# A change to a kernel

A Trainium2 kernel in raw Bass. Each change is traced through the code before it is run; then its result is given, and at the end why.

## The inputs

From the reference program:

~~~python
kernel_name = 'mk_flamingo_gated_d1_seqx_r4_173a1c'
~~~

The reference program's inputs, by name, type and shape:

~~~text
x: float32 [2, 1024, 256]
ctx_1024: float32 [2, 154, 256]
mask_BxS2_bf1: bool [2, 154]
g_xattn: float32 [1]
g_ffn: float32 [1]
L0_xattn_Wq: float32 [256, 256]
L0_xattn_bq: float32 [256]
L0_xattn_Wk: float32 [256, 256]
L0_xattn_bk: float32 [256]
L0_xattn_Wv: float32 [256, 256]
L0_xattn_bv: float32 [256]
L0_xattn_Wo: float32 [256, 256]
L0_xattn_bo: float32 [256]
L0_ffn_Wg: float32 [256, 8]
L0_ffn_W1: float32 [8, 256, 1024]
L0_ffn_b1: float32 [8, 1024]
L0_ffn_W2: float32 [8, 1024, 256]
L0_ffn_b2: float32 [8, 256]
~~~

## The kernel

This version passes the check below. Parts that the changes do not touch are left out, as marked.

~~~python
from contextlib import ExitStack
import concourse.bass as bass
import numpy as np
from concourse import mybir
P = 128
F32, F16, I32, U8 = mybir.dt.float32, mybir.dt.float16, mybir.dt.int32, mybir.dt.uint8
ALU = mybir.AluOpType
ACT = mybir.ActivationFunctionType
AX_X = mybir.AxisListType.X
N_HEADS = 16
TOP_K = 2
EPS = 1e-5
# ... lines 13 to 15 left out
def build(nc, x, ctx, mask, g_xattn, g_ffn, wq, bq, wk, bk, wv, bv, wo, bo, wg, w1, b1, w2, b2, out):
    B, L, D = x.shape
    S = ctx.shape[1]
    E = wg.shape[1]
    F = w1.shape[2]
    N = B * L
    T = N // P
    HD = D // N_HEADS
    VC = 32
    B2_ROWS = 33
    KC = D // P
    NPAIR = N_HEADS // 2
    UT = TILES_PER_UNIT * P
    U = N // UT
    UNITS_PER_BATCH = L // UT
    S2 = S - P
    SP = P + 32
    FC = F // P
    NT = (N * TOP_K + E * (P - 1)) // P
    TAB = (NT + 7) // 8 * 8
    W_CHUNK = 1024
    W_SCALE = 64.0
# ... lines 38 to 41 left out
    ROW_ONE = 96
# ... lines 43 to 46 left out
    x_t = x.rearrange("b l d -> (b l) d").rearrange("(t p) d -> p t d", p=P)
# ... lines 48 to 51 left out
    with es:
        def sb(name, shape, dt=F32):
            return es.enter_context(nc.sbuf_tensor(name, shape, dt))
        def sem(name):
            return es.enter_context(nc.semaphore(name))
# ... lines 57 to 59 left out
        bias_q, bias_o = sb("bias_q", [P, KC]), sb("bias_o", [P, D])
        gates, tanh_g = sb("gates", [P, 2]), sb("tanh_g", [P, 2])
        wg_sb = sb("wg_sb", [P, KC, E])
        b2x, b2_rows = sb("b2x", [B2_ROWS, E, D * 2], U8), sb("b2_rows", [B2_ROWS, P], F16)
        ident, pad_mask = sb("ident", [P, P]), sb("pad_mask", [P, 1])
# ... lines 65 to 68 left out
        W_stage = [sb(f"W_stage{i}", [P, W_CHUNK]) for i in range(2)]
        with ExitStack() as es_setup:
            outer, es = es, es_setup
            X_early = sb("X_early", [P, 4, D])
            b2_stage = sb("b2_stage", [B2_ROWS, E * D])
            sb("W2_early_place", [P, 27136 - 12288 - 1024], U8)
            ctx_a, ctx_b = sb("ctx_a", [P, B, D]), sb("ctx_b", [S2, B, D])
            W_nat = sb("W_nat", [P, 4, KC, D])
            WT_kv = sb("WT_kv", [P, 2, KC, D])
            ctxT = sb("ctxT", [P, KC, B, SP])
            ctxT_late = sb("ctxT_late", [P, KC, B, 4, SP - P])
            b1_nat = sb("b1_nat", [E * FC, P])
            bias_k, bias_v, bias_v_pad = sb("bias_k", [P, KC]), sb("bias_v", [P, D]), sb("bias_v_pad", [P, D])
            stats1 = sb("stats1", [P, T, 6])
            var1, newton1, half_bits1 = sb("var1", [P, T]), sb("newton1", [P, T]), sb("half_bits1", [P, T], I32)
            mask_u8, mask_f = sb("mask_u8", [P, B * S], U8), sb("mask_f", [P, B * S])
            mask_h = sb("mask_h", [P, B * S], F16)
            kf = sb("kf", [P, B, KC, S])
            kh, kl = sb("kh", [P, B, KC, S], F16), sb("kl", [P, B, KC, S], F16)
            v_a = [sb("v_a0", [P, N_HEADS, VC])]
            v_b = [sb("v_b0", [P, 4, 4, VC])]
# ... lines 90 to 92 left out
        with ExitStack() as es_attn:
            outer, es = es, es_attn
            WT_qo = sb("WT_qo", [P, 2, KC, D])
            kst = sb("kst", [P, B, NPAIR, 2, SP], F16)
# ... lines 97 to 100 left out
            qst = [sb(f"qst{i}", [P, NPAIR, UT], F16) for i in range(3)]
# ... lines 102 to 116 left out
        with ExitStack() as es_route:
            outer, es = es, es_route
            before = sb("before", [P, P], F16)
# ... lines 120 to 127 left out
            chosen16 = sb("chosen16", [P, T * E], F16)
# ... lines 129 to 142 left out
        xh, xl = ([sb(f"{n}{i}", [P, KC * P], F16) for i in range(3)] for n in ("xh", "xl"))
        h32 = [sb(f"h32_{i}", [P, FC // 2 * P]) for i in range(4)]
        hh, hl = ([sb(f"{n}{i}", [P, FC // 2 * P], F16) for i in range(4)] for n in ("hh", "hl"))
        y_sb = [sb(f"y_sb{i}", [P, D]) for i in range(3)]
        bank = [es.enter_context(nc.psum_tensor(f"bank{i}", [P, 512], F32)) for i in range(8)]
        XT_BANKS, Y_BANKS, H_BANKS = bank[4:6], bank[6:8], bank[0:4]
# ... lines 149 to 155 stand in the diff
        ctx_turned, ctxT0_made, ctxT1_made = sem("ctx_turned"), sem("ctxT0_made"), sem("ctxT1_made")
        w_turned, wT_made, b1_turned, b1_made = sem("w_turned"), sem("wT_made"), sem("b1_turned"), sem("b1_made")
        kv_filled, kv_made, mask_made = sem("kv_filled"), sem("kv_made"), sem("mask_made")
        kst_sp_landed, kst_pool_landed = sem("kst_sp_landed"), sem("kst_pool_landed")
        v_made, ctx_late_made, kst_late_made = sem("v_made"), sem("ctx_late_made"), sem("kst_late_made")
        bo_gated = sem("bo_gated")
        dve_step = sem("dve_step")
        ln1_done, x_biased = sem("ln1_done"), sem("x_biased")
        pv_evac = sem("pv_evac")
        a_filled, a_evac, q_filled, q_high, q_free = sem("a_filled"), sem("a_evac"), sem("q_filled"), sem("q_high"), sem("q_free")
        qst_landed = [sem(f"qst_landed{i}") for i in range(3)]
        max_landed = [sem(f"max_landed{i}") for i in range(3)]
        s1_filled, rowmax_done, negmax_done = sem("s1_filled"), sem("rowmax_done"), sem("negmax_done")
        s2_filled, exp_done, pv_done = sem("s2_filled"), sem("exp_done"), sem("pv_done")
        x2_done, ln2_done = sem("x2_done"), sem("ln2_done")
# ... lines 171 to 177 stand in the diff
        gathered = [sem(f"gathered{i}") for i in range(3)]
        xt_filled, xh_made, xl_made = sem("xt_filled"), sem("xh_made"), sem("xl_made")
        h_filled, gelu_done, hh_made, hl_made = sem("h_filled"), sem("gelu_done"), sem("hh_made"), sem("hl_made")
        h_used, y_made, scattered = sem("h_used"), sem("y_made"), sem("scattered")
        def x_unit(u):
            return X_early[:, 2 * u:2 * u + 2, :] if u < 2 else X_late[:, 2 * u - 4:2 * u - 2, :]
        ITEMS = NPAIR + 2
        FRAMES = range(U + 2)
        def live(u):
            return 0 <= u < U
        A_USES = [("xT", 0), ("xT", 1), ("maxT", 0), ("xT", 2)]
        A_USES += [(k, u + d) for u in FRAMES for k, d in (("xn2T", -2), ("outT", -1), ("attnT", -1), ("maxT", 1), ("xT", 3)) if live(u + d)]
        Q_USES = [("q", 0), ("q", 1), ("q", 2)]
        Q_USES += [(k, u + d) for u in FRAMES for k, d in (("logits", -2), ("outT", -1), ("wo", -1), ("q", 3)) if live(u + d)]
# ... lines 192 to 198 stand in the diff
                  for e in range(E) for k in range(KC)]
        chunks += [(w2[e, k * P:(k + 4) * P, :].rearrange("(c p) d -> p c d", p=P),
                    *(W2[:, v, e, k * D * 2:(k + 4) * D * 2].bitcast(F16) for v in range(2)))
                   for e in range(E) for k in range(0, FC, 4)]
        SETUP_CHUNKS = 4
# ... lines 204 to 210 stand in the diff
            for r in rs:
# ... lines 212 to 219 stand in the diff
        def send_query_low(engine, v):
            for r in range(4):
                engine.dma_start(qst[v % 3][32:64, r:NPAIR:4, :],
                                 ql[32 * r:32 * r + 32, :, :]).then_inc(qst_landed[v % 3], 16)
        block = es.enter_context(nc.Block())
        @block.sync
# ... lines 226 to 242 stand in the diff
                    sp.dma_start(qst[v % 3][ROW_MAX:ROWS, :, j * P:(j + 1) * P],
                                 negmaxT[16 * j:16 * j + 16, :].unsqueeze(1).broadcast_to([16, NPAIR, P])
                                 ).then_inc(max_landed[v % 3], 16)
            def send_query(v):
                sp.wait_ge(q_high, v + 1)
                if v >= 3:
                    sp.wait_ge(s2_filled, ITEMS * (v - 2))
                send_query_high(sp, v)
                sp.wait_ge(q_free, q_nth["q", v])
                send_query_low(sp, v)
# ... lines 253 to 255 left out
            for u in FRAMES:
                if live(u + 1):
                    send_maxima(u + 1)
                if live(u - 1):
                    v = u - 1
                    sp.wait_ge(ln2_done, v + 1)
                    sp.dma_start(xn2_t[:, 2 * v:2 * v + 2, :], xn2[:, :, :]).then_inc(xn2_stored, 16)
                    sp.dma_start(out_t[:, 2 * v:2 * v + 2, :], x_unit(v)).then_inc(x2_stored, 16)
                    if v == 0:
                        sp.dma_start(out[N:N + P, :], X_early[:, 0, :]).then_inc(x2_stored, 16)
                if live(u + 3):
                    send_query(u + 3)
            sp.wait_ge(x2_stored, 16 * (U + 1))
        @block.gpsimd
        def _(pool):
            nc.gpsimd.memset(ident[:, :], 0.0).then_inc(ident_zeroed, 1)
            nc.gpsimd.memset(pad_mask[:, :], 1.0).then_inc(ident_zeroed, 1)
            pool.wait_ge(ident_zeroed, 2)
            nc.gpsimd.affine_select(out=ident[:, :], in_=ident[:, :], compare_op=ALU.not_equal, fill=1.0, base=0,
                                    pattern=[[-1, P]], channel_multiplier=1).then_inc(consts_made, 1)
            for j in range(4):
                pool.wait_ge(consts_made, j + 1)
                part = pad_mask[32 * j:32 * j + 32, :]
# ... lines 279 to 281 left out
            for b in range(B):
                nc.gpsimd.memset(kst[:, b, :, :, :], 0.0).then_inc(kst_zeroed, 1)
            pool.wait_ge(kst_zeroed, B)
            for b in range(B):
                sel = kst[ROW_ONE:ROW_ONE + 32, b, :, :, 0:S].rearrange("p n a s -> p (n a) s")
                nc.gpsimd.affine_select(out=sel, in_=sel, compare_op=ALU.not_equal, fill=1.0, base=-1,
                                        pattern=[[-1, N_HEADS], [0, S]], channel_multiplier=1).then_inc(select_made, 1)
            def load(n):
                src = chunks[n][0]
                dst = W_stage[n % 2][:, :]
# ... lines 292 to 315 stand in the diff
            nc.gpsimd.memset(ones[:, :], 1.0).then_inc(consts2_made, 1)
            nc.gpsimd.memset(before[:, :], 1.0).then_inc(consts2_made, 1)
            nc.gpsimd.memset(lower[:, :, :], 1.0).then_inc(consts2_made, 1)
# ... lines 319 to 343 left out
            pool.wait_ge(x2_stored, 16 * (U + 1))
            for t in range(NT):
                if t + 5 < NT:
# ... lines 347 to 373 stand in the diff
                    act.wait_ge(q_filled, q_nth["outT", v - 1])
                nc.scalar.activation(outT[:, n, :], PV_BANKS[n][:, :], ACT.Copy).then_inc(pv_evac, 1)
            def evacuate_x(v):
# ... lines 377 to 379 left out
                nc.scalar.activation(xnT[:, :, :].rearrange("p c t -> p (c t)"), A_BANK[:, :], ACT.Copy).then_inc(a_evac, 1)
            def query_high(v):
# ... lines 382 to 384 left out
                for c in range(KC):
                    ins = nc.scalar.activation(qh[:, c, :], Q_BANK[:, c * UT:(c + 1) * UT], ACT.Identity, bias=bias_q[:, c:c + 1])
                ins.then_inc(q_high, 1)
            def evacuate_maxima(v):
                act.wait_ge(a_filled, a_nth["maxT", v])
                if v >= 1:
                    act.wait_ge(max_landed[(v - 1) % 3], MAX_PER_USE * ((v - 1) // 3 + 1))
# ... lines 392 to 430 stand in the diff
                        g = ITEMS * u + i
                        act.wait_ge(s2_filled, g + 1)
                        if g >= 3:
# ... lines 434 to 439 stand in the diff
                        v = u - 2
                        act.wait_ge(a_filled, a_nth["xn2T", v])
                        act.wait_ge(q_filled, q_nth["wo", v])
                        nc.scalar.activation(xn2T[:, :, :, :].rearrange("p j c t -> p (j c t)"), A_BANK[:, :], ACT.Copy).then_inc(a_evac, 1)
                    if i == 4 and live(u - 1):
# ... lines 445 to 448 left out
                        nc.scalar.activation(attnT[:, :, :, :].rearrange("p j c t -> p (j c t)"), A_BANK[:, :], ACT.Copy).then_inc(a_evac, 1)
# ... lines 450 to 457 left out
                    if i in W_SLOTS[u]:
                        weights_high(SETUP_CHUNKS + w_steps.index((u, i)))
            act.wait_ge(q_free, len(Q_USES))
            act.wait_ge(xn2_stored, 16 * U)
            nc.scalar.activation(exp_z[:, :, :], Z[:, :, :], ACT.Exp, scale=-1.0).then_inc(exp_z_made, 1)
            def to_high(t):
# ... lines 464 to 466 left out
                nc.scalar.activation(xh[t % 3][:, :], XT_BANKS[t % 2][:, 0:KC * P], ACT.Copy).then_inc(xh_made, 1)
# ... lines 468 to 470 left out
            def gelu(s):
# ... lines 472 to 480 left out
                for m in range(FC // 2):
                    ins = nc.scalar.activation(h32[s % 4][:, m * P:(m + 1) * P], H_BANKS[s % 4][:, m * P:(m + 1) * P],
                                               ACT.Gelu_apprx_tanh, scale=1.0 / W_SCALE, bias=biases[m])
# ... lines 484 to 494 left out
        def _(dve):
            steps = [0]
            def step(ins):
# ... lines 498 to 512 stand in the diff
                step(ins)
                for j in range(2 * len(src)):
                    ins = nc.vector.bn_aggr(mv[:, j, :], stats[:, j, :])
                step(ins)
                step(nc.vector.tensor_scalar(var[:, :], mv[:, :, 1], EPS, None, ALU.add))
                step(nc.vector.tensor_scalar(half_bits[:, :], var[:, :].bitcast(I32), 1, None, ALU.logical_shift_right))
                nc.vector.tensor_scalar(var[:, :], var[:, :], -0.5, None, ALU.mult)
                step(nc.vector.tensor_scalar(rstd[:, :].bitcast(I32), half_bits[:, :], -1, RSQRT_MAGIC, ALU.mult, ALU.add))
            def refine_rstd(times, var, rstd, newton):
                for _ in range(times):
                    step(nc.vector.tensor_tensor(newton[:, :], rstd[:, :], rstd[:, :], ALU.mult))
                    step(nc.vector.tensor_tensor(newton[:, :], newton[:, :], var[:, :], ALU.mult))
                    step(nc.vector.scalar_tensor_tensor(out=rstd[:, :], in0=newton[:, :], scalar=1.5, in1=rstd[:, :], op0=ALU.add, op1=ALU.mult))
            def normalise(dst, src, mv, rstd):
                for j in range(2):
                    ins = nc.vector.tensor_scalar(dst[:, j, :], src[:, j, :], mv[:, j, 0:1], rstd[:, j:j + 1], ALU.subtract, ALU.mult)
                return ins
            def layernorm1(v):
                if v >= 1:
                    dve.wait_ge(q_filled, q_nth["q", v - 1])
                normalise(xn, x_unit(v), mv1[:, 2 * v:2 * v + 2, :], rstd1[:, 2 * v:2 * v + 2]).then_inc(ln1_done, 1)
# ... lines 534 to 538 left out
            def first_norm(units):
                for u in units:
                    dve.wait_ge(x_loaded[u], 16)
                tiles = slice(2 * units[0], 2 * units[-1] + 2)
                row_moments([x_unit(u) for u in units], stats1[:, tiles, :], mv1[:, tiles, :], var1[:, tiles], rstd1[:, tiles], half_bits1[:, tiles])
                refine_rstd(3, var1[:, tiles], rstd1[:, tiles], newton1[:, tiles])
            def query_low(v):
                dve.wait_ge(q_high, v + 1)
                if v >= 1:
                    dve.wait_ge(qst_landed[(v - 1) % 3], QST_PER_USE * ((v - 1) // 3 + 1))
                for c in range(KC):
                    ins = nc.vector.scalar_tensor_tensor(out=ql[:, c, :], in0=Q_BANK[:, c * UT:(c + 1) * UT], scalar=bias_q[:, c:c + 1],
                                                         in1=qh[:, c, :], op0=ALU.add, op1=ALU.subtract)
                ins.then_inc(q_free, 1)
            def reduce_maxima(v, n):
                g = 2 * NPAIR * v + n
                dve.wait_ge(s1_filled, g + 1)
                nc.vector.reduce_max(rowmax[:, 2 * n:2 * n + 2],
                                     S1_BANKS[g % 2][:, 0:2 * S].rearrange("p (a s) -> p a s", a=2),
                                     AX_X).then_inc(rowmax_done, 1)
            def negate_maxima(v):
                dve.wait_ge(rowmax_done, 2 * NPAIR * (v + 1))
                if v >= 1:
                    dve.wait_ge(a_filled, a_nth["maxT", v - 1])
                nc.vector.tensor_scalar(negmax[:, :], rowmax[:, :], -1.0, None, ALU.mult).then_inc(negmax_done, 1)
            def weights_low(n):
                if n == E * KC:
                    dve.wait_ge(kst_late_made, 1)
                if n == len(chunks) - 4:
                    dve.wait_ge(pv_done, ITEMS * UNITS_PER_BATCH)
                dve.wait_ge(w_high, n + 1)
# ... lines 570 to 581 stand in the diff
                                                    scalar=bias_k[:, c:c + 1], in1=mask_f[:, :].rearrange("p (b s) -> p b s", b=B),
                                                    op0=ALU.add, op1=ALU.mult))
                nc.vector.tensor_copy(kh[:, :, c, :], kf[:, :, c, :]).then_inc(kv_made, 1)
                dve.wait_ge(kv_made, 2 * c + 1)
                nc.vector.tensor_tensor(kl[:, :, c, :], kf[:, :, c, :], kh[:, :, c, :], ALU.subtract).then_inc(kv_made, 1)
            row = slice(ROW_ONE, ROW_ONE + 1)
            nc.vector.tensor_scalar(mask_h[row, :], mask_f[row, :], -MASK_ADDEND, MASK_ADDEND, ALU.mult, ALU.add).then_inc(mask_row_made, 1)
            dve.wait_ge(ctxT0_made, 1)
            dve.wait_ge(ctxT1_made, 1)
            nc.vector.tensor_copy(ctxT_late[:, :, :, :, :].rearrange("p k b j s -> p (k b) j s"),
# ... lines 592 to 609 stand in the diff
                                              bias_v[:, :].rearrange("p (h d) -> p h d", h=N_HEADS), ALU.add)
            ins.then_inc(v_made, 1)
            dve.wait_ge(kv_filled, 4)
            for b in range(B):
                for j in range(4):
                    rows = slice(32 * j, 32 * j + 32)
                    ins = nc.vector.scalar_tensor_tensor(
                        out=v_b[b][rows, :, j, 0:HD],
                        in0=V_BANKS[1][rows, b * D:(b + 1) * D].rearrange("p (q j d) -> p q j d", q=4, j=4)[:, :, j, :],
                        scalar=pad_mask[rows, 0:1],
# ... lines 620 to 650 stand in the diff
                        nc.vector.memset(b2_rows[0:1, :], 1.0)
                        nc.vector.memset(b2_rows[last, :], 1.0)
                        dve.wait_ge(b2_high, 1)
                        nc.vector.scalar_tensor_tensor(out=b2_low, in0=b2_stage[last, :], scalar=W_SCALE, in1=b2_low,
                                                       op0=ALU.mult, op1=ALU.subtract).then_inc(b2_made, 1)
# ... lines 656 to 659 left out
                    if i == 3 and live(u + 1):
                        negate_maxima(u + 1)
# ... lines 662 to 669 left out
                    if i == 4 and live(u + 3):
                        layernorm1(u + 3)
                    if i == 5 and live(u - 1):
                        v = u - 1
                        dve.wait_ge(q_filled, q_nth["wo", v])
                        dve.wait_ge(x_biased, v + 1)
                        unit = x_unit(v).rearrange("p j d -> p (j d)")
                        nc.vector.scalar_tensor_tensor(out=unit, in0=Q_BANK[:, :], scalar=tanh_g[:, 0:1], in1=unit,
                                                       op0=ALU.mult, op1=ALU.add).then_inc(q_free, 1)
                        dve.wait_ge(q_free, q_nth["wo", v])
# ... lines 680 to 682 left out
                    if i == 7 and live(u - 1):
# ... lines 684 to 686 left out
                        normalise(xn2, x_unit(v), mv, rstd).then_inc(ln2_done, 1)
# ... lines 688 to 704 left out
            nc.vector.tensor_scalar(chosen16[:, :], rank[:, :], float(TOP_K), None, ALU.is_lt).then_inc(chosen_made, 1)
# ... lines 706 to 730 left out
            for n in range(0, M, PLACES):
                nc.vector.tensor_tensor(at_place[:, n:n + PLACES, :], place_f[:, n:n + PLACES].unsqueeze(2).broadcast_to([P, PLACES, P]),
                                        iota_slot[:, :].unsqueeze(1).broadcast_to([P, PLACES, P]), ALU.is_equal).then_inc(at_place_made, 1)
# ... lines 734 to 742 left out
            nc.vector.scalar_tensor_tensor(out=scatter_tab[:, :], in0=empty[:, :], scalar=spare_row[:, 0:1], in1=token_m1[:, :],
                                           op0=ALU.mult, op1=ALU.add).then_inc(tables_made, 1)
            def to_low(t):
                dve.wait_ge(xh_made, t + 1)
                nc.vector.tensor_tensor(xl[t % 3][:, :], XT_BANKS[t % 2][:, 0:KC * P], xh[t % 3][:, :], ALU.subtract).then_inc(xl_made, 1)
            def split_h(s):
# ... lines 749 to 753 left out
                nc.vector.tensor_tensor(hl[s % 4][:, :], h32[s % 4][:, :], hh[s % 4][:, :], ALU.subtract).then_inc(hl_made, 1)
            def weigh_y(t):
# ... lines 756 to 758 left out
                nc.vector.tensor_scalar(y_sb[t % 3][:, :], Y_BANKS[t % 2][:, 0:D], gate_tab[:, t:t + 1], None, ALU.mult).then_inc(y_made, 1)
# ... lines 760 to 769 left out
        def _(pe):
            pe.wait_ge(consts_made, 1)
            pe.wait_ge(ctx_loaded, 32)
            for b in range(B):
# ... lines 774 to 776 left out
                ins.then_inc(ctx_turned, 1)
# ... lines 778 to 782 left out
            pe.wait_ge(wk_loaded, 16)
            turn_weights(1, bank[2])
            pe.wait_ge(wq_loaded, 16)
            turn_weights(0, bank[3])
            pe.wait_ge(ctxT0_made, 1)
            pe.wait_ge(ctxT1_made, 1)
# ... lines 789 to 802 left out
            def softmax_v(g):
# ... lines 804 to 811 left out
                for a in range(2):
                    rhs = probs[:, g % 3, a, :]
                    if kind == "pair":
                        q, j = divmod(2 * n + a, 4)
                        dst, lhs = PV_BANKS[q // 2][VC * j:VC * (j + 1), q % 2 * UT:(q % 2 + 1) * UT], v_a[b][:, 2 * n + a, :]
                    else:
                        dst, lhs = PV_BANKS[n][:, a * UT:(a + 1) * UT], v_b[b][:, 2 * n + a, :, :].rearrange("p j c -> p (j c)")
                    ins = nc.tensor.matmul(dst, lhs, rhs, start=(i % 5 == 0 and a == 0), stop=(i % 5 == 4), skip_group_check=True)
                ins.then_inc(pv_done, 1)
            def max_scores(v, n):
                b = v // UNITS_PER_BATCH
                g = 2 * NPAIR * v + n
                j, p = divmod(n, NPAIR)
# ... lines 825 to 832 stand in the diff
                    pe.wait_ge(rowmax_done, g - 1)
                nc.tensor.matmul(S1_BANKS[g % 2][:, 0:2 * S].rearrange("p (a s) -> p a s", a=2), qst[v % 3][0:ROW_MAX, p, j * P:(j + 1) * P],
                                 kst[0:ROW_MAX, b, p, :, 0:S], start=True, stop=True).then_inc(s1_filled, 1)
            def turn_values(j, dst):
                for q in range(4):
                    ins = nc.tensor.transpose(dst[:, q * P:(q + 1) * P], outT[:, q // 2, q % 2 * UT + j * P:q % 2 * UT + (j + 1) * P], ident[:, :])
                return ins
            def turn_x(v):
                a_use("xT", v)
                pe.wait_ge(ln1_done, v + 1)
                for c in range(KC):
                    for j in range(2):
                        ins = nc.tensor.transpose(A_BANK[:, c * UT + j * P:c * UT + (j + 1) * P], xn[:, j, c * P:(c + 1) * P], ident[:, :])
# ... lines 846 to 853 left out
            def turn_maxima(v):
                a_use("maxT", v)
                pe.wait_ge(negmax_done, v + 1)
                nc.tensor.transpose(A_BANK[0:2 * N_HEADS, 0:P], negmax[:, :], ident[:, :]).then_inc(a_filled, 1)
# ... lines 858 to 860 left out
            pe.wait_ge(wv_loaded, 16)
            turn_weights(2, bank[0])
            pe.wait_ge(wo_loaded, 16)
# ... lines 864 to 870 stand in the diff
            ins.then_inc(kv_filled, 1)
            pe.wait_ge(ctx_late_made, 1)
            for b in range(B):
                for k in range(KC):
# ... lines 875 to 885 stand in the diff
                max_scores(1, n)
            for u in FRAMES:
                for i in range(ITEMS):
                    if i == 0 and live(u - 1):
                        softmax_v(ITEMS * u - 1)
                    if live(u):
# ... lines 892 to 903 left out
                        if kind == "pair":
                            for a in range(2):
                                ins = nc.tensor.matmul(dst[:, a * UT:(a + 1) * UT], kst[0:ROWS, b, n, a, 0:P], qst[u % 3][0:ROWS, n, :],
# ... lines 907 to 1005 left out
            def layer1(t, m, weights):
# ... lines 1007 to 1018 left out
                if m % (FC // 2) == FC // 2 - 1:
                    ins.then_inc(h_filled, 1)
            def layer2(t, m, both, row):
                s = 2 * t + m // (FC // 2)
                if m == 0 and t >= 2:
                    pe.wait_ge(y_made, t - 1)
                if m % (FC // 2) == 0:
# ... lines 1026 to 1030 left out
                nc.tensor.matmul(y, hh[s % 4][:, cut], both[0], start=False, stop=False)
                nc.tensor.matmul(y, hh[s % 4][:, cut], both[1], start=False, stop=False)
                ins = nc.tensor.matmul(y, hl[s % 4][:, cut], both[0], start=False, stop=(m == FC - 1))
                if m % (FC // 2) == FC // 2 - 1:
# ... lines 1035 to 1041 stand in the diff
            for s in range(2 * NT + LEAD):
                if s % 2 == 0 and s < 2 * NT:
                    expert[s // 2] = pe.snap(pe_expert[s // 2], min_val=0, max_val=E - 1)
                for m in range(FC // 2 * (s % 2), FC // 2 * (s % 2 + 1)):
                    t, m2 = s // 2, (m + FC // 2) % FC
# ... lines 1047 to 1060 left out
_INS = ["x", "ctx_1024", "mask_BxS2_bf1", "g_xattn", "g_ffn", "L0_xattn_Wq", "L0_xattn_bq", "L0_xattn_Wk", "L0_xattn_bk",
        "L0_xattn_Wv", "L0_xattn_bv", "L0_xattn_Wo", "L0_xattn_bo", "L0_ffn_Wg", "L0_ffn_W1", "L0_ffn_b1", "L0_ffn_W2", "L0_ffn_b2"]
def kernel(**inputs):
# ... lines 1064 to 1075 left out
    B, L, D = inputs["x"].shape
# ... lines 1077 to 1080 left out
~~~

## The check

Each version is built for the chip and then run in the instruction-level simulator with its race detector on. The run must end, and the outputs must be finite and agree with the reference within bounds. A version can fail by a data race, a semaphore race, a deadlock, NaN or inf, wrong values, a read of memory that it has not written, or a refusal by the build. The simulator fills memory that was never written with NaN and refuses most reads of bytes that still belong to an earlier tile.

## Change 1, to the kernel above

~~~diff
--- before.py
+++ after.py
@@ -149,7 +149,7 @@
         K_BANKS, V_BANKS = bank[6:8], (bank[3], bank[2])
         S2_BANKS, PV_BANKS, A_BANK, Q_BANK, S1_BANKS = bank[0:2], bank[2:4], bank[4], bank[5], bank[6:8]
         x_loaded = [sem(f"x_loaded{u}") for u in range(U)]
-        ctx_loaded, bias_loaded = sem("ctx_loaded"), sem("bias_loaded")
+        ctx_loaded, mask_loaded, kq_bias_loaded, bias_loaded = (sem(n) for n in ("ctx_loaded", "mask_loaded", "kq_bias_loaded", "bias_loaded"))
         wk_loaded, wq_loaded, wv_loaded, wo_loaded = (sem(f"{n}_loaded") for n in ("wk", "wq", "wv", "wo"))
         kst_zeroed, ident_zeroed, consts_made, select_made = sem("kst_zeroed"), sem("ident_zeroed"), sem("consts_made"), sem("select_made")
         mask_row_made, mask_row_landed, tanh_made = sem("mask_row_made"), sem("mask_row_landed"), sem("tanh_made")
@@ -171,7 +171,7 @@
         xn2_stored = sem("xn2_stored")
         consts2_made = sem("consts2_made")
         w_staged, w_used, w_ready = [sem("w_staged0"), sem("w_staged1")], sem("w_used"), sem("w_ready")
-        w_high = sem("w_high")
+        w_high, w_setup_ready = sem("w_high"), sem("w_setup_ready")
         exp_z_made, chosen_made, ranked = sem("exp_z_made"), sem("chosen_made"), sem("ranked")
         at_place_made, tab_filled, tables_made = sem("at_place_made"), sem("tab_filled"), sem("tables_made")
         b2_zeroed, b2_loaded, b2_high, b2_made, x2_stored = sem("b2_zeroed"), sem("b2_loaded"), sem("b2_high"), sem("b2_made"), sem("x2_stored")
@@ -192,7 +192,7 @@
         a_nth = {use: n + 1 for n, use in enumerate(A_USES)}
         q_nth = {use: n + 1 for n, use in enumerate(Q_USES)}
         QST_PER_USE, MAX_PER_USE = 12 * 16, 2 * 16
-        KST_LANDED = 16 * 12
+        KST_SP, KST_POOL = 16 * 8, 16 * 16
         def item_heads(i):
             return ("pair", i - 1 - i // 5) if i % 5 else ("late", i // 5)
         chunks = [(w1[e, k * P:(k + 1) * P, :], *(W1[:, v, e, k * F * 2:(k + 1) * F * 2].bitcast(F16) for v in range(2)))
@@ -204,7 +204,7 @@
         W_SLOTS = {u: ((0, 3, 7), (0, 3, 6, 8))[u % 2] if u < U else () for u in FRAMES}
         w_steps = [(u, i) for u in FRAMES for i in W_SLOTS[u]]
         assert len(w_steps) == len(chunks) - SETUP_CHUNKS
-        bias_at = {0: 0, **{SETUP_CHUNKS + w_steps.index((u - 1, W_SLOTS[u - 1][0])): u for u in range(1, U)}}
+        bias_at = {SETUP_CHUNKS - 1: 0, **{SETUP_CHUNKS + w_steps.index((u - 1, W_SLOTS[u - 1][0])): u for u in range(1, U)}}
         def max_items(u, i):
             return [(u + 1, NPAIR + 2 * i + k) for k in range(2)] if i < 4 else [(u + 2, 2 * (i - 6) + k) for k in range(2)] if i >= 6 else []
         def stack_keys(engine, grp, src, rs, landed):
@@ -212,8 +212,8 @@
                 row = 32 * grp + 16 * (r % 2)
                 engine.dma_start(kst[row:row + 16, :, r // 2:NPAIR:4, r % 2, 0:S],
                                  src[16 * r:16 * r + 16, :, :, :].rearrange("p b c s -> p (b c) s")).then_inc(landed, 16)
-        def send_query_high(engine, v):
-            for grp in (0, 2):
+        def send_query_high(engine, v, groups=(0, 2)):
+            for grp in groups:
                 for r in range(4):
                     engine.dma_start(qst[v % 3][32 * grp:32 * grp + 32, r:NPAIR:4, :],
                                      qh[32 * r:32 * r + 32, :, :]).then_inc(qst_landed[v % 3], 16)
@@ -226,17 +226,23 @@
         def _(sp):
             sp.dma_start(ctx_a[:, :, :], ctx[:, 0:P, :].rearrange("b s d -> s b d")).then_inc(ctx_loaded, 16)
             sp.dma_start(ctx_b[:, :, :], ctx[:, P:S, :].rearrange("b s d -> s b d")).then_inc(ctx_loaded, 16)
-            for n, w, loaded in ((1, wk, wk_loaded), (0, wq, wq_loaded)):
+            sp.dma_start(x_unit(0), x_t[:, 0:2, :]).then_inc(x_loaded[0], 16)
+            for n, w, loaded in ((0, wq, wq_loaded), (2, wv, wv_loaded), (3, wo, wo_loaded)):
                 sp.dma_start(W_nat[:, n, :, :], w.rearrange("(c p) d -> p c d", p=P)).then_inc(loaded, 16)
-            sp.dma_start(x_unit(0), x_t[:, 0:2, :]).then_inc(x_loaded[0], 16)
-            for n, w, loaded in ((2, wv, wv_loaded), (3, wo, wo_loaded)):
-                sp.dma_start(W_nat[:, n, :, :], w.rearrange("(c p) d -> p c d", p=P)).then_inc(loaded, 16)
-            for u in range(1, U):
+            for u in range(1, 4):
                 sp.dma_start(x_unit(u), x_t[:, 2 * u:2 * u + 2, :]).then_inc(x_loaded[u], 16)
             sp.wait_ge(kst_zeroed, 2)
             sp.wait_ge(kv_made, 2 * KC - 1)
             stack_keys(sp, 0, kh, range(8), kst_sp_landed)
-            stack_keys(sp, 1, kh, range(4), kst_sp_landed)
+            sp.wait_ge(select_made, 2)
+            sp.wait_ge(mask_row_made, 1)
+            for b in range(B):
+                sp.dma_start(kst[ROW_ONE:ROW_ONE + 1, b, :, :, 0:S].rearrange("p n a s -> p (n a) s"),
+                             mask_h[ROW_ONE:ROW_ONE + 1, b * S:(b + 1) * S].unsqueeze(1).broadcast_to([1, N_HEADS, S])).then_inc(mask_row_landed, 16)
+            sp.wait_ge(q_high, 1)
+            send_query_high(sp, 0, (2,))
+            for u in range(4, U):
+                sp.dma_start(x_unit(u), x_t[:, 2 * u:2 * u + 2, :]).then_inc(x_loaded[u], 16)
             def send_maxima(v):
                 sp.wait_ge(a_evac, a_nth["maxT", v])
                 for j in range(2):
@@ -292,24 +298,32 @@
                 if len(src.shape) == 3:
                     dst = dst.rearrange("p (c d) -> p c d", c=4)
                 pool.dma_start(dst, src).then_inc(w_staged[n % 2], 16)
+            pool.wait_ge(x_loaded[0], 16)
             load(0)
-            load(1)
             pool.wait_ge(kst_zeroed, 2)
+            pool.wait_ge(kv_made, 2 * KC - 1)
+            stack_keys(pool, 1, kh, range(8), kst_pool_landed)
             pool.wait_ge(kv_made, 2 * KC)
             stack_keys(pool, 2, kl, range(8), kst_pool_landed)
-            stack_keys(pool, 1, kh, range(4, 8), kst_pool_landed)
+            load(1)
             pool.wait_ge(select_made, B)
             nc.gpsimd.memset(b2_stage[:, :], 0.0).then_inc(b2_zeroed, 1)
             pool.wait_ge(b2_zeroed, 1)
-            pool.wait_ge(bo_gated, 1)
-            for n in range(len(chunks)):
+            for n, (_, high, low) in enumerate(chunks):
                 if n in bias_at:
                     u = bias_at[n]
+                    pool.wait_ge(bo_gated, 1)
                     pool.wait_ge(ln1_done, u + 1)
                     nc.gpsimd.tensor_tensor(x_unit(u), x_unit(u),
                                             bias_o[:, :].unsqueeze(1).broadcast_to([P, 2, D]), ALU.add).then_inc(x_biased, 1)
+                if n < SETUP_CHUNKS:
+                    pool.wait_ge(w_high, n + 1)
+                    nc.gpsimd.tensor_tensor(low, W_stage[n % 2][:, :], high, ALU.subtract).then_inc(w_setup_ready, 1)
                 if n + 2 < len(chunks):
-                    pool.wait_ge(w_ready, n + 1)
+                    if n < SETUP_CHUNKS:
+                        pool.wait_ge(w_setup_ready, n + 1)
+                    else:
+                        pool.wait_ge(w_ready, n + 1 - SETUP_CHUNKS)
                     load(n + 2)
             pool.wait_ge(q_free, len(Q_USES))
             pool.wait_ge(xn2_stored, 16 * U)
@@ -347,27 +361,23 @@
                     gather(t + 5)
                 scatter(t)
             pool.wait_ge(scattered, 16 * NT)
-        BIAS_DMAS = 9
+        BIAS_DMAS = 6
         @block.scalar
         def _(act):
+            act.dma_start(W_nat[:, 1, :, :], wk.rearrange("(c p) d -> p c d", p=P)).then_inc(wk_loaded, 16)
+            act.dma_start(mask_u8[:, :], mask.rearrange("b s -> (b s)").partition_broadcast(P)).then_inc(mask_loaded, 16)
             with nc.allow_non_contiguous_dma(reason="bias columns"):
-                act.dma_start(bias_q[:, :], bq.rearrange("(c p) -> p c", p=P)).then_inc(bias_loaded, 16)
-                act.dma_start(bias_k[:, :], bk.rearrange("(c p) -> p c", p=P)).then_inc(bias_loaded, 16)
-            act.dma_start(bias_v[:, :], bv.partition_broadcast(P)).then_inc(bias_loaded, 16)
-            act.dma_start(bias_o[:, :], bo.partition_broadcast(P)).then_inc(bias_loaded, 16)
-            act.dma_start(gates[:, 0:1], g_xattn.partition_broadcast(P)).then_inc(bias_loaded, 16)
-            act.dma_start(gates[:, 1:2], g_ffn.partition_broadcast(P)).then_inc(bias_loaded, 16)
-            act.dma_start(mask_u8[:, :], mask.rearrange("b s -> (b s)").partition_broadcast(P)).then_inc(bias_loaded, 16)
-            act.dma_start(wg_sb[:, :, :], wg.rearrange("(c p) e -> p c e", p=P)).then_inc(bias_loaded, 16)
-            act.dma_start(b1_nat[:, :], b1.rearrange("e (m p) -> (e m) p", p=P)).then_inc(bias_loaded, 16)
-            act.wait_ge(bias_loaded, 16 * BIAS_DMAS)
-            nc.scalar.activation(tanh_g[:, :], gates[:, :], ACT.Tanh).then_inc(tanh_made, 1)
+                act.dma_start(bias_k[:, :], bk.rearrange("(c p) -> p c", p=P)).then_inc(kq_bias_loaded, 16)
+                act.dma_start(bias_q[:, :], bq.rearrange("(c p) -> p c", p=P)).then_inc(kq_bias_loaded, 16)
             def weights_high(n):
                 if n == E * KC:
                     act.wait_ge(x2_stored, 16 * 3)
                     act.wait_ge(b2_made, 1)
                 act.wait_ge(w_staged[n % 2], 16 * (n // 2 + 1))
-                nc.scalar.activation(chunks[n][1], W_stage[n % 2][:, :], ACT.Copy, scale=W_SCALE).then_inc(w_high, 1)
+                ins = nc.scalar.activation(chunks[n][1], W_stage[n % 2][:, :], ACT.Copy, scale=W_SCALE)
+                if n < SETUP_CHUNKS:
+                    ins = nc.scalar.activation(W_stage[n % 2][:, :], W_stage[n % 2][:, :], ACT.Copy, scale=W_SCALE)
+                ins.then_inc(w_high, 1)
             def evacuate_values(v, n):
                 act.wait_ge(pv_done, ITEMS * v + 5 * (n + 1))
                 if v >= 1:
@@ -392,39 +402,41 @@
                 nc.scalar.activation(negmaxT[:, :], A_BANK[0:2 * N_HEADS, 0:P], ACT.Copy).then_inc(a_evac, 1)
             act.wait_ge(ctx_turned, 1)
             nc.scalar.activation(ctxT[:, :, 0, 0:S], bank[0][:, 0:KC * SP].rearrange("p (c s) -> p c s", c=KC)[:, :, 0:S], ACT.Copy).then_inc(ctxT0_made, 1)
+            act.dma_start(bias_v[:, :], bv.partition_broadcast(P)).then_inc(bias_loaded, 16)
+            act.dma_start(bias_o[:, :], bo.partition_broadcast(P)).then_inc(bias_loaded, 16)
             for n, dst in enumerate((WT_kv[:, 0, :, :], WT_qo[:, 0, :, :])):
                 act.wait_ge(w_turned, n + 1)
                 nc.scalar.activation(dst.rearrange("p c d -> p (c d)"), bank[2 + n][:, :], ACT.Copy).then_inc(wT_made, 1)
+            act.dma_start(gates[:, 0:1], g_xattn.partition_broadcast(P)).then_inc(bias_loaded, 16)
+            act.dma_start(gates[:, 1:2], g_ffn.partition_broadcast(P)).then_inc(bias_loaded, 16)
+            act.dma_start(wg_sb[:, :, :], wg.rearrange("(c p) e -> p c e", p=P)).then_inc(bias_loaded, 16)
+            act.dma_start(b1_nat[:, :], b1.rearrange("e (m p) -> (e m) p", p=P)).then_inc(bias_loaded, 16)
             evacuate_x(0)
+            act.wait_ge(kq_bias_loaded, 32)
             query_high(0)
             act.wait_ge(q_high, 1)
-            send_query_high(act, 0)
+            send_query_high(act, 0, (0,))
             act.wait_ge(q_free, q_nth["q", 0])
             send_query_low(act, 0)
-            act.wait_ge(select_made, 2)
-            act.wait_ge(mask_row_made, 1)
-            for b in range(B):
-                act.dma_start(kst[ROW_ONE:ROW_ONE + 1, b, :, :, 0:S].rearrange("p n a s -> p (n a) s"),
-                              mask_h[ROW_ONE:ROW_ONE + 1, b * S:(b + 1) * S].unsqueeze(1).broadcast_to([1, N_HEADS, S])).then_inc(mask_row_landed, 16)
             for n, dst in enumerate((WT_kv[:, 1, :, :], WT_qo[:, 1, :, :])):
                 act.wait_ge(w_turned, n + 3)
                 nc.scalar.activation(dst.rearrange("p c d -> p (c d)"), bank[n][:, :], ACT.Copy).then_inc(wT_made, 1)
-            weights_high(0)
+            act.wait_ge(bias_loaded, 16 * BIAS_DMAS)
+            nc.scalar.activation(tanh_g[:, :], gates[:, :], ACT.Tanh).then_inc(tanh_made, 1)
             evacuate_x(1)
             query_high(1)
-            weights_high(1)
+            weights_high(0)
             act.wait_ge(b1_turned, 1)
             nc.scalar.activation(b1T[:, :, :].bitcast(F32).rearrange("p e m -> p (e m)"), bank[0][:, 0:E * FC], ACT.Copy).then_inc(b1_made, 1)
             act.wait_ge(b2_zeroed, 1)
             for row in (0, B2_ROWS - 1):
                 act.dma_start(b2_stage[row:row + 1, :], b2.rearrange("e d -> (e d)").unsqueeze(0)).then_inc(b2_loaded, 16)
+            weights_high(1)
             evacuate_maxima(0)
             evacuate_x(2)
             query_high(2)
-            act.wait_ge(b2_loaded, 32)
-            nc.scalar.activation(b2x[:, :, :].bitcast(F16).rearrange("p e d -> p (e d)"), b2_stage[:, :], ACT.Copy, scale=W_SCALE).then_inc(b2_high, 1)
-            for n in range(2, SETUP_CHUNKS):
-                weights_high(n)
+            weights_high(2)
+            weights_high(3)
             for u in FRAMES:
                 for i in range(ITEMS):
                     if live(u):
@@ -434,6 +446,9 @@
                             act.wait_ge(pv_done, g - 2)
                         nc.scalar.activation(probs[:, g % 3, :, :].rearrange("p a t -> p (a t)"), S2_BANKS[g % 2][:, :],
                                              ACT.Exp, scale=SCORE_SCALE).then_inc(exp_done, 1)
+                    if u == 0 and i == 4:
+                        act.wait_ge(b2_loaded, 32)
+                        nc.scalar.activation(b2x[:, :, :].bitcast(F16).rearrange("p e d -> p (e d)"), b2_stage[:, :], ACT.Copy, scale=W_SCALE).then_inc(b2_high, 1)
                     if i == 0 and live(u - 1):
                         evacuate_values(u - 1, 1)
                     if i == 0 and live(u - 2):
@@ -498,15 +513,10 @@
                 steps[0] += 1
                 ins.then_inc(dve_step, 1)
                 dve.wait_ge(dve_step, steps[0])
+            two_ones = float(np.array([1.0, 1.0], np.float16).view(np.float32)[0])
             for i in range(3):
-                nc.vector.memset(qst[i][ROW_ONE:ROW_ONE + 1, :, :], 1.0)
+                nc.vector.memset(qst[i][ROW_ONE:ROW_ONE + 1, :, :].bitcast(F32), two_ones)
             nc.vector.memset(ctxT[:, :, :, S:SP], 0.0)
-            for b in range(B):
-                nc.vector.memset(v_b[b][:, :, :, :], 0.0)
-                ins = nc.vector.memset(v_a[b][:, :, :], 0.0)
-            step(ins)
-            for b in range(B):
-                nc.vector.memset(v_a[b][:, :, HD:HD + 1], 1.0)
             def row_moments(src, stats, mv, var, rstd, half_bits):
                 for j in range(2 * len(src)):
                     ins = nc.vector.bn_stats(stats[:, j, :], src[j // 2][:, j % 2, :])
@@ -570,12 +580,13 @@
                 _, high, low = chunks[n]
                 nc.vector.scalar_tensor_tensor(out=low, in0=W_stage[n % 2][:, :], scalar=W_SCALE, in1=high,
                                                op0=ALU.mult, op1=ALU.subtract).then_inc(w_ready, 1)
+            dve.wait_ge(ctx_turned, 2)
+            nc.vector.tensor_copy(ctxT[:, :, 1, 0:S], bank[1][:, 0:KC * SP].rearrange("p (c s) -> p c s", c=KC)[:, :, 0:S]).then_inc(ctxT1_made, 1)
+            dve.wait_ge(mask_loaded, 16)
+            step(nc.vector.tensor_copy(mask_f[:, :], mask_u8[:, :]))
             first_norm([0])
             layernorm1(0)
-            dve.wait_ge(ctx_turned, 2)
-            nc.vector.tensor_copy(ctxT[:, :, 1, 0:S], bank[1][:, 0:KC * SP].rearrange("p (c s) -> p c s", c=KC)[:, :, 0:S]).then_inc(ctxT1_made, 1)
-            dve.wait_ge(bias_loaded, 16 * BIAS_DMAS)
-            step(nc.vector.tensor_copy(mask_f[:, :], mask_u8[:, :]))
+            dve.wait_ge(kq_bias_loaded, 32)
             for c in range(KC):
                 dve.wait_ge(kv_filled, c + 1)
                 step(nc.vector.scalar_tensor_tensor(out=kf[:, :, c, :], in0=K_BANKS[c][:, 0:B * S].rearrange("p (b s) -> p b s", b=B),
@@ -592,18 +603,28 @@
                                   ctxT[:, :, :, P:SP].rearrange("p k b s -> p (k b) s").unsqueeze(2).broadcast_to([P, KC * B, 4, SP - P])
                                   ).then_inc(ctx_late_made, 1)
             query_low(0)
+            for b in range(B):
+                nc.vector.memset(v_b[b][:, :, :, :], 0.0)
+                ins = nc.vector.memset(v_a[b][:, :, :], 0.0)
+            step(ins)
+            first_norm([1, 2, 3])
+            layernorm1(1)
+            for b in range(B):
+                nc.vector.memset(v_a[b][:, :, HD:HD + 1], 1.0)
             dve.wait_ge(consts_made, 5)
-            nc.vector.tensor_scalar(bias_v_pad[:, :], bias_v[:, :], pad_mask[:, 0:1], None, ALU.mult)
-            dve.wait_ge(tanh_made, 1)
-            nc.vector.tensor_scalar(bias_o[:, :], bias_o[:, :], tanh_g[:, 0:1], None, ALU.mult).then_inc(bo_gated, 1)
-            first_norm([1, 2])
-            layernorm1(1)
             for j in range(4):
                 for b in range(B):
                     nc.vector.tensor_copy(v_b[b][32 * j:32 * j + 32, :, j, HD:HD + 1],
                                           pad_mask[32 * j:32 * j + 32, :].unsqueeze(1).broadcast_to([32, 4, 1]))
-            query_low(1)
-            weights_low(0)
+            for n in range(2 * NPAIR):
+                if n == NPAIR:
+                    query_low(1)
+                reduce_maxima(0, n)
+            negate_maxima(0)
+            layernorm1(2)
+            dve.wait_ge(tanh_made, 1)
+            nc.vector.tensor_scalar(bias_o[:, :], bias_o[:, :], tanh_g[:, 0:1], None, ALU.mult).then_inc(bo_gated, 1)
+            step(nc.vector.tensor_scalar(bias_v_pad[:, :], bias_v[:, :], pad_mask[:, 0:1], None, ALU.mult))
             dve.wait_ge(kv_filled, 3)
             for b in range(B):
                 ins = nc.vector.tensor_tensor(v_a[b][:, :, 0:HD], V_BANKS[0][:, b * D:(b + 1) * D].rearrange("p (h d) -> p h d", h=N_HEADS),
@@ -620,31 +641,24 @@
                         in1=bias_v_pad[rows, :].rearrange("p (q j d) -> p q j d", q=4, j=4)[:, :, j, :],
                         op0=ALU.mult, op1=ALU.add)
             ins.then_inc(v_made, 1)
-            for landed in (kst_sp_landed, kst_pool_landed):
-                dve.wait_ge(landed, KST_LANDED)
+            dve.wait_ge(kst_sp_landed, KST_SP)
+            dve.wait_ge(kst_pool_landed, KST_POOL)
             dve.wait_ge(mask_row_landed, 16 * B)
             for b in range(B):
                 ins = nc.vector.tensor_copy(kst_late[b][:, :, :].rearrange("p n (a s) -> p (n a) s", a=2),
                                             kst[:, b, :, :, P:SP].rearrange("p n a s -> p (n a) s"))
             ins.then_inc(kst_late_made, 1)
-            weights_low(1)
-            for n in range(2 * NPAIR):
-                reduce_maxima(0, n)
-            negate_maxima(0)
-            layernorm1(2)
             for n in range(NPAIR):
                 reduce_maxima(1, n)
             query_low(2)
-            for n in range(2, SETUP_CHUNKS):
-                weights_low(n)
             for u in FRAMES:
                 for i in range(ITEMS):
                     for v, n in max_items(u, i):
                         if live(v):
                             reduce_maxima(v, n)
-                    if u == 0 and i == 1:
-                        first_norm(list(range(3, U)))
                     if u == 0 and i == 5:
+                        first_norm(list(range(4, U)))
+                    if u == 1 and i == 0:
                         last = slice(B2_ROWS - 1, B2_ROWS)
                         b2_low = b2x[last, :, :].bitcast(F16).rearrange("p e d -> p (e d)")
                         step(nc.vector.memset(b2_rows[:, :], 0.0))
@@ -825,8 +839,8 @@
                 if n == 0:
                     pe.wait_ge(qst_landed[v % 3], QST_PER_USE * (v // 3 + 1))
                     if v == 0:
-                        for landed in (kst_sp_landed, kst_pool_landed):
-                            pe.wait_ge(landed, KST_LANDED)
+                        pe.wait_ge(kst_sp_landed, KST_SP)
+                        pe.wait_ge(kst_pool_landed, KST_POOL)
                         pe.wait_ge(mask_row_landed, 16 * B)
                         pe.wait_ge(kv_made, 2 * KC)
                 if g >= 2:
@@ -864,7 +878,12 @@
             turn_weights(3, bank[1])
             turn_x(1)
             query(1)
+            pe.wait_ge(bias_loaded, 16 * BIAS_DMAS)
             pe.wait_ge(wT_made, 3)
+            nc.tensor.transpose(bank[0][:, 0:E * FC], b1_nat[:, :], ident[0:E * FC, 0:E * FC]).then_inc(b1_turned, 1)
+            for n in range(2 * NPAIR):
+                max_scores(0, n)
+            turn_maxima(0)
             for b in range(B):
                 for k in range(KC):
                     ins = nc.tensor.matmul(V_BANKS[0][:, b * D:(b + 1) * D], ctxT[:, k, b, 0:P], WT_kv[:, 1, k, :], start=(k == 0), stop=(k == KC - 1))
@@ -875,11 +894,6 @@
                     ins = nc.tensor.matmul(V_BANKS[1][:, b * D:(b + 1) * D], ctxT_late[:, k, b, :, :].rearrange("p j s -> p (j s)"),
                                            WT_kv[:, 1, k, :], start=(k == 0), stop=(k == KC - 1))
             ins.then_inc(kv_filled, 1)
-            pe.wait_ge(bias_loaded, 16 * BIAS_DMAS)
-            nc.tensor.transpose(bank[0][:, 0:E * FC], b1_nat[:, :], ident[0:E * FC, 0:E * FC]).then_inc(b1_turned, 1)
-            for n in range(2 * NPAIR):
-                max_scores(0, n)
-            turn_maxima(0)
             turn_x(2)
             query(2)
             for n in range(NPAIR):
@@ -1035,7 +1049,8 @@
                     ins.then_inc(h_used, 1)
             turn(0)
             pe.wait_ge(b2_made, 1)
-            pe.wait_ge(w_ready, len(chunks))
+            pe.wait_ge(w_setup_ready, SETUP_CHUNKS)
+            pe.wait_ge(w_ready, len(chunks) - SETUP_CHUNKS)
             pe.wait_ge(tables_made, 1)
             load_experts(0)
             expert = {}
~~~

### Trace

1. Hunks in diff order.
- Semaphores: `bias_loaded` is split into `mask_loaded`, `kq_bias_loaded` and `bias_loaded`; `w_setup_ready` is added.
- `KST_LANDED` becomes `KST_SP` = 128 and `KST_POOL` = 256. `bias_at` moves unit 0 to chunk 3. `send_query_high` takes `groups`.
- SP: `wk` leaves this queue, loads are reordered, keys are reduced to group 0, and the mask rows, query group 2 and late x loads are added.
- Pool: key group 1 moves here, chunks 0-3 get their low halves here, and the load waits change.
- ACT: `wk` and mask loads come first, bias loads are spread out, `W_stage` is scaled in place for chunks 0-3, tanh and the `b2_high` work move.
- DVE: `qst` memset as F32, value memsets moved, maxima of unit 0 before the value evacuation, `weights_low(0..3)` removed, `b2_low` moved to frame 1.
- PE: b1 transpose and unit 0 maxima before V; final waits split.

2. Sizes. `W_CHUNK` = 1024 fits F = 1024, D = 256, so KC = 2. With E = 8 there are 16 + 16 = 32 chunks; 28 slots at 3 or 4 per unit give U = 8. These agree with `assert len(w_steps) == len(chunks) - SETUP_CHUNKS`. Three more semaphores stay below the 256 on the core, of which some are reserved, on the printed names.

3. Bias loads. Does each count match? `bias_loaded` has bias_v, bias_o, two gates, wg_sb and b1_nat: 6 DMAs, and `BIAS_DMAS = 6` gives 96. `kq_bias_loaded` has 2 DMAs and is awaited at 32 by DVE and by ACT before `query_high(0)`. `mask_loaded` has one. All waits ask for the full sum, as the Trainium skill's DMA page demands. DVE no longer waits on `bias_loaded` itself; it reads bias_o, tanh_g and bias_v after `dve.wait_ge(tanh_made, 1)`, and ACT's tanh follows `act.wait_ge(bias_loaded, 16 * BIAS_DMAS)`. PE reads b1_nat after its own wait. Closed.

4. Keys. SP sends `range(8)` of group 0: 8 × 16 = 128. Pool sends 8 of kh and 8 of kl: 256. Both equal the constants at PE and DVE. `kv_made` goes kh0, kl0, kh1, kl1, so 3 covers both kh halves and 4 both kl halves. Both queues wait `kst_zeroed` 2. The mask rows write row 96 after `select_made` 2 and `mask_row_made` 1; they land 32 = 16 * B. Closed.

5. Query 0. Does `qst_landed[0]` still reach 192? ACT group 0: 4 DMAs; SP group 2: 4; ACT low: 4. Twelve in all. SP reads qh after `q_high` 1. Overwriting qh in `query_high(1)` is guarded in omitted lines; `query_low(1)` prints its own wait on 192 for ql. SP's own path to group 2 needs `kv_made` 3 and `mask_row_made`, which DVE issues before it needs any of query 0's transfers. No cycle.

6. Chunks 0-3. ACT reads `W_stage[n % 2]` for the high half, then reads and overwrites it with the scaled value. Is the overwrite a race with the first read? The second activation consumes nothing that the first produced; it is a write after an earlier read in one pipe, and that it needs no wait is likely, not shown. `w_high` sits on the second, so it follows both. Pool then does `low = W_stage - high` after `w_high` n+1, with `w_setup_ready`. The scale is 64, so W·64 is exact in fp32 and the low half equals the former `W*64 - high`. All operands are SBUF, legal for GpSimd.

7. Slot reuse. n = 0: `w_high` 1, low, `w_setup_ready` 1, load(2) into slot 0. n = 1: load(3) into slot 1. n = 2: load(4). n = 3: bias of unit 0, low, load(5). n = 4: bias of unit 1, `w_ready` ≥ 4+1-4 = 1, load(6). n = 29: `w_ready` ≥ 26, load(31). `w_ready` is now raised only by `weights_low(n)` for n ≥ 4; the omitted DVE calls in the frames must supply all 28. PE ends with 4 and 28. ACT's `w_staged` for chunk 2 is 32 on slot 0, which load(2) completes. Closed.

8. Deadlock through Pool? Pool reaches chunk 0 after `b2_zeroed`, which needs its own memset, `select_made`, `kv_made` and `x_loaded[0]`. ACT waits `b2_zeroed` after `weights_high(0)`: no cycle. Chunk 3 needs `bo_gated`, which DVE gives after `negate_maxima(0)`, `layernorm1(2)` and tanh; none of these needs chunk 3. ACT's `weights_high(2)` needs load(2), which precedes that bias. Closed.

9. Setup order on PE and DVE. PE: `turn_x(1)`, `query(1)`, b1 transpose into bank[0] after `wT_made` 3, 16 max_scores, `turn_maxima(0)`, V. DVE: `query_low(0)`, `first_norm([1, 2, 3])`, `layernorm1(1)`, then reductions 0-7, `query_low(1)`, reductions 8-15, negate, `layernorm1(2)`, then `kv_filled` 3. `query_low(1)` waits `q_high` 2: ACT reaches it after `wT_made` 4, tanh and `evacuate_x(1)`, none of which waits for a maximum. PE's max_scores(0, 10) waits rowmax 9, given after `query_low(1)`; no return edge. PE's V follows `negmax_done` 1, and DVE waits for V only after giving it. ACT's `evacuate_maxima(0)`, then x 2, follows the order of `A_USES`. SP's omitted lines hold the sends between; either order of maxima 0 and query 1 is satisfiable from what ACT and DVE print.

10. PSUM. b1 goes to bank[0], whose former content left by `wT_made` 3; V uses banks 3 and 2, evacuated under `wT_made` 1 and 2; S1 uses banks 6 and 7, whose K products DVE has read by `kv_made` 4, awaited by max_scores(0, 0). No two engines meet in a bank.

11. Value memsets. v_a and v_b are zeroed and followed by `step(ins)` before the HD column is set, and V is added later; `v_made` follows all. The early `step` is gone: does the ctxT pad still land before the late copy? `step(nc.vector.tensor_copy(mask_f...))` comes after that memset in the same FIFO, and the late copy comes after. Closed. PE's reading of the pad, through `ctxT_late`, follows `ctx_late_made`, raised by a later DVE instruction.

12. The `qst` memset: row 96 viewed as F32 takes bits 0x3C003C00, a normal fp32 value, so the immediate is exact and each half reads 1.0. UT is even.

13. Norms. Units 1-3 are loaded before SP's first wait, and `layernorm1(3)` at frame 0, i = 4 uses the early norm. Units 4-7 are normed at frame 0, i = 5; `layernorm1(4)` comes in frame 1. SP issues those loads after `q_high` 1 and before `send_maxima`, so nothing in the frames blocks them.

14. b2. ACT makes `b2_high` in frame 0, i = 4, after `b2_loaded` 32; DVE makes b2_low in frame 1, i = 0. Chunk 16 is step 12, in frame 3, so `act.wait_ge(b2_made, 1)` is met in time. stats1, used later now, is rewritten, if at all, by weight chunks of frames 3 and beyond, after DVE's norm in frame 0.

15. Forecast. No fault was found. The riskiest new access is the in-place scaling of `W_stage` with Pool's read; `pool.wait_ge(w_high, n + 1)` and `w_setup_ready` close it. The remaining doubt lies in the omitted SP and qh lines. The version is expected to pass.

Verdict before the run: it passes the check (chance of passing: 84 in 100).

### Result

The version passed the check. It also gave the right result on a Trainium2 chip.

## Why change 1 passed

A near version failed with a data race:

~~~text
RaceCondition: Single-core race (core 0)
READ(stats1) without proper synchronization with prior op WRITE(stats1) which is DVE instruction #40, but this READ is only synchronized with DVE instructions through #39.
Prior Instruction I-2853 : DVE BNStats wait:S[x_loaded3]>=16 out=[dt.float32@stats1_set+12:[[96, 128], [1, 6]]] in=[dt.float32@X_early_set+512:[[1024, 128], [1, 256]]] 
Current Instruction I-2860 : DVE BNStatsAggregate wait:S[dve_step]>=18 out=[dt.float32@mv1_set+4:[[32, 128], [1, 2]]] in=[dt.float32@stats1_set+12:[[96, 128], [1, 6]]] 
~~~

From that version to this one (the hunks that bear on the fault; 4 others are left out):

~~~diff
--- before.py
+++ after.py
@@ -604,7 +607,7 @@
                 nc.vector.memset(v_b[b][:, :, :, :], 0.0)
                 ins = nc.vector.memset(v_a[b][:, :, :], 0.0)
+            step(ins)
             first_norm([1, 2, 3])
             layernorm1(1)
-            step(ins)
             for b in range(B):
                 nc.vector.memset(v_a[b][:, :, HD:HD + 1], 1.0)
~~~

The place that could most easily have broken is the step counter on DVE. `step` does `steps[0] += 1`, `ins.then_inc(dve_step, 1)` and `dve.wait_ge(dve_step, steps[0])` in one go, so it protects only when no other counted step is emitted between the instruction it is given and the call. In this version `step(ins)` stands directly behind the memsets of `v_b` and `v_a`, before `first_norm([1, 2, 3])`, so increments and awaited values rise in the same order.

In the near version the memset came before `first_norm` and `step(ins)` after `layernorm1(1)`. The late call hung an increment on an already emitted memset. That memset raised `dve_step` ahead of the norm's own steps, and each wait in the norm was then met one increment early. The message shows it: the BNStatsAggregate waits `S[dve_step]>=18`, yet is synchronised only through DVE instruction #39, while the BNStats that wrote the slice it reads, `stats1_set+12`, is #40, the first BNStats of this norm. The rule that a wait must not be satisfiable by the increments of instructions ahead of the one it is meant to cover comes from the code and this message. The Trainium skill's VectorE page adds that the DRAIN does not make a same-engine read-after-write safe.

The four other hunks between the two versions are not printed; this message does not test them.

The trace in hindsight. The forecast was right, but the deciding place was not examined: step 11 says only that the memsets are "followed by `step(ins)` before the HD column is set", which is equally true of the near version; the position before `first_norm` is what matters. Step 7 records that `w_ready` is "now raised only by `weights_low(n)` for n ≥ 4" without asking why. In step 6 the second activation "consumes nothing that the first produced", so the pair is a write after a read and the VectorE page's read-after-write warning does not bear on it; the pass shows only that the checker did not report that pair. Steps 5, 7 and 9 lean on left-out lines for qh's guard, the frame calls of `weights_low`, and SP's sends. No printed count is false.

To carry over. When a helper attaches an increment and waits on a running count, check that it is called immediately after its instruction, before any other counted step is emitted.
